# Softmax-weight rounding shared between the Vector and GpSimd engines, with the low-half pass of the split attention steps reordered

A Trainium2 kernel in raw Bass, reviewed for correctness before it was run.

## The reference

~~~python
import numpy as np
import jax
import jax.numpy as jnp
def _softmax(x, axis=-1):
    return jax.nn.softmax(x, axis=axis)
def _gelu(x):
    return jax.nn.gelu(x, approximate=True)
def _silu(x):
    return jax.nn.silu(x)
def _sigmoid(x):
    return jax.nn.sigmoid(x)
def _layernorm(x, axis=-1, eps=1e-05):
    m = jnp.mean(x, axis=axis, keepdims=True)
    v = jnp.var(x, axis=axis, keepdims=True)
    return (x - m) / jnp.sqrt(v + eps)
def _scatter_add(tgt, idx, src, axis=0):
    return tgt.at[idx].add(src)
def _segment_sum(src, seg, n):
    return jax.ops.segment_sum(src, seg, n)
kernel_name = 'mk_cond_seq_d1_seqx_r2_a3c5b6'
def setup_inputs(seed: int=0):
    np.random.seed(seed)
    _w = jnp.asarray
    def _rec_inputs():
        import jax
        import jax.numpy as jnp
        _rk = jax.random.key(seed)
        x = -0.0003482 + 1 * jax.random.normal(jax.random.fold_in(_rk, 1), (2, 2048, 576), jnp.float32)
        _lenS = 2048 - jax.random.randint(jax.random.fold_in(_rk, 7), (2,), 0, max(1, 2048 // 4) + 1, jnp.int32)
        _lenS2 = 2048 - jax.random.randint(jax.random.fold_in(_rk, 8), (2,), 0, max(1, 2048 // 4) + 1, jnp.int32)
        cond_1152 = 0.00257642 + 1.0011 * jax.random.normal(jax.random.fold_in(_rk, 11), (2, 576), jnp.float32)
        return (x, cond_1152)
    x, cond_1152 = _rec_inputs()
    def _L0_cond_setup():
        import jax, jax.numpy as jnp
        import numpy as np
        H = 576
        NH = 16
        HD = H // NH
        MLP = int(H * 4.0)
        EPS = 1e-06
        def _ln(z, scale=None):
            m = jnp.mean(z, axis=-1, keepdims=True)
            v = jnp.mean(jnp.square(z - m), axis=-1, keepdims=True)
            y = (z - m) * jax.lax.rsqrt(v + EPS)
            if scale is not None:
                y = y * scale
            return y
        key = jax.random.key(seed)
        ks = jax.random.split(key, 16)
        B, N = (16, 512)
        x = jax.random.normal(ks[0], (B, N, H), dtype=jnp.float32)
        c = jax.random.normal(ks[1], (B, H), dtype=jnp.float32)
        def xav(k, fan_in, fan_out):
            lim = np.sqrt(6.0 / (fan_in + fan_out))
            return jax.random.uniform(k, (fan_in, fan_out), jnp.float32, -lim, lim)
        w_mod = 0.02 * jax.random.normal(ks[2], (H, 6 * H), dtype=jnp.float32)
        b_mod = 0.02 * jax.random.normal(ks[3], (6 * H,), dtype=jnp.float32)
        w_qkv = xav(ks[4], H, 3 * H)
        b_qkv = jnp.zeros((3 * H,), jnp.float32)
        g_q = jnp.ones((HD,), jnp.float32)
        g_k = jnp.ones((HD,), jnp.float32)
        w_proj = xav(ks[5], H, H)
        b_proj = jnp.zeros((H,), jnp.float32)
        w1 = xav(ks[6], H, MLP)
        b1 = jnp.zeros((MLP,), jnp.float32)
        w2 = xav(ks[7], MLP, H)
        b2 = jnp.zeros((H,), jnp.float32)
        return dict(x=x, c=c, w_mod=w_mod, b_mod=b_mod, w_qkv=w_qkv, b_qkv=b_qkv, g_q=g_q, g_k=g_k, w_proj=w_proj, b_proj=b_proj, w1=w1, b1=b1, w2=w2, b2=b2)
    _L0_cond_all = _L0_cond_setup()
    _L0_cond_in = {k: v for k, v in _L0_cond_all.items() if k in ('w_mod', 'b_mod', 'w_qkv', 'b_qkv', 'g_q', 'g_k', 'w_proj', 'b_proj', 'w1', 'b1', 'w2', 'b2')}
    del _L0_cond_all
    return {'x': x, 'cond_1152': cond_1152, 'L0_cond_w_mod': _L0_cond_in['w_mod'], 'L0_cond_b_mod': _L0_cond_in['b_mod'], 'L0_cond_w_qkv': _L0_cond_in['w_qkv'], 'L0_cond_b_qkv': _L0_cond_in['b_qkv'], 'L0_cond_g_q': _L0_cond_in['g_q'], 'L0_cond_g_k': _L0_cond_in['g_k'], 'L0_cond_w_proj': _L0_cond_in['w_proj'], 'L0_cond_b_proj': _L0_cond_in['b_proj'], 'L0_cond_w1': _L0_cond_in['w1'], 'L0_cond_b1': _L0_cond_in['b1'], 'L0_cond_w2': _L0_cond_in['w2'], 'L0_cond_b2': _L0_cond_in['b2']}
def reference(x, cond_1152, L0_cond_w_mod, L0_cond_b_mod, L0_cond_w_qkv, L0_cond_b_qkv, L0_cond_g_q, L0_cond_g_k, L0_cond_w_proj, L0_cond_b_proj, L0_cond_w1, L0_cond_b1, L0_cond_w2, L0_cond_b2):
    import jax
    import jax.numpy as jnp
    def _L0_cond_ref(x, c, w_mod, b_mod, w_qkv, b_qkv, g_q, g_k, w_proj, b_proj, w1, b1, w2, b2):
        import jax, jax.numpy as jnp
        import numpy as np
        H = 576
        NH = 16
        HD = H // NH
        MLP = int(H * 4.0)
        EPS = 1e-06
        def _ln(z, scale=None):
            m = jnp.mean(z, axis=-1, keepdims=True)
            v = jnp.mean(jnp.square(z - m), axis=-1, keepdims=True)
            y = (z - m) * jax.lax.rsqrt(v + EPS)
            if scale is not None:
                y = y * scale
            return y
        B, N, _ = x.shape
        mod = jax.nn.swish(c) @ w_mod + b_mod
        sh_msa, sc_msa, g_msa, sh_mlp, sc_mlp, g_mlp = jnp.split(mod, 6, axis=1)
        xn = _ln(x) * (1 + sc_msa[:, None, :]) + sh_msa[:, None, :]
        qkv = xn @ w_qkv + b_qkv
        qkv = qkv.reshape(B, N, 3, NH, HD).transpose(2, 0, 3, 1, 4)
        q, k, v = (qkv[0], qkv[1], qkv[2])
        q = _ln(q, g_q)
        k = _ln(k, g_k)
        attn = jax.nn.softmax(jnp.einsum('bhqd,bhkd->bhqk', q, k) * HD ** (-0.5), axis=-1)
        o = jnp.einsum('bhqk,bhkd->bhqd', attn, v)
        o = o.transpose(0, 2, 1, 3).reshape(B, N, H) @ w_proj + b_proj
        x = x + g_msa[:, None, :] * o
        xn2 = _ln(x) * (1 + sc_mlp[:, None, :]) + sh_mlp[:, None, :]
        h = jax.nn.gelu(xn2 @ w1 + b1, approximate=True)
        x = x + g_mlp[:, None, :] * (h @ w2 + b2)
        return x
    x = _L0_cond_ref(x, cond_1152, L0_cond_w_mod, L0_cond_b_mod, L0_cond_w_qkv, L0_cond_b_qkv, L0_cond_g_q, L0_cond_g_k, L0_cond_w_proj, L0_cond_b_proj, L0_cond_w1, L0_cond_b1, L0_cond_w2, L0_cond_b2)
    return x
_drawn_inputs = setup_inputs
def setup_inputs(seed=0):
    import zlib
    import numpy as np
    out = dict(_drawn_inputs(seed))
    spreads = {'L0_cond_b_qkv': (0.0, 0.33),
     'L0_cond_g_q': (1.0, 0.6),
     'L0_cond_g_k': (1.0, 0.6),
     'L0_cond_b_proj': (0.0, 0.289),
     'L0_cond_b1': (0.0, 0.361),
     'L0_cond_b2': (0.0, 0.329)}
    factors = {'L0_cond_b_mod': 4.309}
    for name, (base, spread) in spreads.items():
        noise = np.random.default_rng([zlib.crc32(name.encode()), seed]).standard_normal(out[name].shape)
        drawn = base * np.exp(spread * noise) if base else spread * noise
        out[name] = jnp.asarray(drawn.astype(out[name].dtype))
    for name, factor in factors.items():
        out[name] = (out[name] * factor).astype(out[name].dtype)
    return out
~~~

## The kernel before

This version passed the check below.

Parts that the change does not touch are left out, as marked.

~~~python
import concourse.bass as bass
import numpy as np
from concourse import mybir
from collections import namedtuple
from contextlib import ExitStack
F32 = mybir.dt.float32
F16 = mybir.dt.float16
F32R = mybir.dt.float32r
BF16 = mybir.dt.bfloat16
I32 = mybir.dt.int32
ALU = mybir.AluOpType
ACT = mybir.ActivationFunctionType
AX = mybir.AxisListType
B, N, H = 2, 2048, 576
NH = 16
HD = H // NH
MLP = 4 * H
EPS = 1e-6
P = 128
KF = H // P
KT = H - KF * P
KC = KF + 1
CH = 512
TPC = CH // P
NCH = N // CH
NT = N // P
GH = 4
NG = NH // GH
GW = GH * HD
QK = 2 * GH
RW = HD + 1
HP = P // 2
SW = 3 * HD + 1
SP = 112
FT = MLP // P
HALF = H // 2
WS = 64.0
STEPS = NT // 2
UNITS = GH * NCH
LAG = 3
NP = 4
WHOLE = 4
SPLIT = (0, 5, 6, 7)
SPLITS = len(SPLIT)
VL = HP
VW = VL + RW
SAFE = 64.0
OT = 2
OS = 2 * 16
def bcast(ap, axis, n):
    v = ap.unsqueeze(axis)
    shape = list(v.shape)
    shape[axis] = n
    return v.broadcast_to(shape)
class Start:
    AHEAD = 2
    SLICED = KC + 1
    COLS = 3 * GW
    def __init__(self, nc, ctx, keep, place, ps, wq, xhi, x, c, w_mod, b_mod, w_qkv, b_qkv, g_q, g_k, b2, gates_dram):
        sb = lambda n, s, d, at: place("st_" + n, s, d, at)
        sem = lambda n: ctx.enter_context(nc.semaphore("st_" + n))
# ... lines 62 to 161 left out
    def gains(self, dve):
# ... lines 163 to 167 left out
        nc.vector.tensor_reduce(bound[:, 0:1], keep.gain[:, :], AX.X, ALU.max,
                                apply_absolute_value=True).then_inc(self.gain_step, 1)
        dve.wait_ge(self.gain_step, 2)
        nc.vector.tensor_scalar(bound[:, 1:2], bound[:, 0:1], float(HD), SAFE, ALU.mult, ALU.is_gt).then_inc(self.gain_step, 1)
# ... lines 172 to 256 left out
    def centre_word(self, pool, n, i):
# ... lines 258 to 262 left out
        pool.wait_ge(self.w_mean, m + 1)
        pool.tensor_tensor(heads, heads, bcast(self.lone_mean[:, :], 2, HD), ALU.subtract).then_inc(self.w_centred, 1)
    def high_word(self, act, n, i):
        cols, word, wq = self.group_cols(self.AHEAD + n), self.word[n][i], self.wq
# ... lines 267 to 277 left out
    def low_word(self, dve, n, i):
# ... lines 279 to 286 left out
        last.then_inc(self.w_low, 1)
def split_products(xhi, xlo, w, tokens, cols, bias=True):
    for k in range(KF):
        yield xhi[:, k, tokens], w[:, k, cols]
# ... lines 291 to 297 left out
def attention_mlp(nc, keep, place, x, c, w_mod, b_mod, w_qkv, b_qkv, g_q, g_k, b2, sums_dram, den_dram, rden_dram, mods_dram, out, halves,
                  w_proj, b_proj, w1, b1, w2, gates_dram):
    with ExitStack() as ctx:
        sem = lambda n: ctx.enter_context(nc.semaphore("at_" + n))
        xf = x.rearrange("b n h -> (b n) h")
        GROUPS = B * NG
        TILES = (GROUPS - 1) * NT
        STATS_IN, RSTD_IN, HATS_IN = NG - 4, NG - 3, NG - 2
        LATE_FROM = 9
        HOLE = 11 * P
        SINGLES_FROM = 4
        single_msq = sem('single_msq')
        EPS_BY_POOL = range(UNITS // 2 + 2, UNITS + 2)
        HAT_GROUPS, HAT_FIRST, HAT_TRIPLES, HAT_SPLIT = (HATS_IN, HATS_IN + 1), (0, 6, 10), (5, 3), 3
        PARTS = ((0, 0, 4, 2, 0), (1, 0, 4, 4, 1), (2, 0, 2, 5, 2), (2, 2, 4, 6, 3), (3, 0, 1, 7, 4), (3, 1, 2, 8, 4), (3, 2, 3, 9, 5), (3, 3, 4, 10, 5))
        RAWS, STORED = 10, (4, 4, 2, 2, 2, 2)
# ... lines 314 to 346 left out
        ps = ctx.enter_context(nc.psum_tensor("at_ps", [P, 8, 512], F32))
# ... lines 348 to 351 left out
        def tile_bank(X, c0, c1):
            return tile_pair[:, bass.ds((X % 2) * CH + c0, c1 - c0)]
        x_loaded = [sem("x_loaded0"), sem("x_loaded1")]
        stats_ready, mv_ready, var_ready, rstd_ready, y_ready = sem("stats"), sem("mv"), sem("var"), sem("rstd"), sem("y")
        xt_ready, aff_ready, xhi_ready, xlo_ready = sem("xt"), sem("aff"), sem("xhi"), sem("xlo")
        qkv_ready, raw_ready = sem("qkv"), sem("raw")
        sq_ready, ssq_ready, msq_ready, hrstd_ready = sem("sq"), sem("ssq"), sem("msq"), sem("hrstd")
        yn_ready, yg_ready, high_ready, low_ready = sem("yn"), sem("yg"), sem("high"), sem("low")
        tq_stored = [sem(f"tq_stored{n}") for n in range(len(STORED))]
        scores_ready, exp_done, pv_done = sem("scores"), sem("exp"), sem("pv")
        half_ready, oT_ready, oT_stored = sem("half"), sem("oT"), sem("oT_stored")
        pr_ready, low_p_ready, low_p_used = sem("pr"), sem("low_p"), sem("low_p_used")
        v_blank, v_high, head_ready = sem("v_blank"), sem("v_high"), sem("head")
        t_mm, t_sq, t_ssq, t_msq, t_rstd, t_yn, t_yg, t_high, t_low, t_stored = (
            sem("t_" + n) for n in ("mm", "sq", "ssq", "msq", "rstd", "yn", "yg", "high", "low", "stored"))
        n_loaded, n_stats, n_mv, n_var, n_rstd = (sem("n_" + n) for n in ("loaded", "stats", "mv", "var", "rstd"))
        n_rows, n_hole, n_scaled, n_hat, n_hi, n_lo, n_turned = (
            sem("n_" + n) for n in ("rows", "hole", "scaled", "hat", "hi", "lo", "turned"))
        w_loaded, w_high, w_low, w_stored = sem("w_loaded"), sem("w_high"), sem("w_low"), sem("w_stored")
        SLICED = NG
        SLICES = Mlp.SLICES
# ... lines 373 to 377 left out
        g_scores, g_max, g_diag, g_row, g_done = sem("g_scores"), sem("g_max"), sem("g_diag"), sem("g_row"), sem("g_done")
        ends = Ends(t_mm, t_yn, t_stored, scores_ready, pv_done, exp_done, oT_ready, oT_stored)
        start = Start(nc, ctx, keep, place, ps, wq, xhi, x, c, w_mod, b_mod, w_qkv, b_qkv, g_q, g_k, b2, gates_dram)
        rest = Mlp(nc, ctx, keep, place, ps, ends, x, sums_dram, den_dram, rden_dram, out, halves, b1, gates_dram)
        hole, hole_later = [qkT[(HATS_IN + 1) % 2], qkT[HATS_IN % 2], qkT[HATS_IN % 2]], [start.later[HATS_IN % 2], start.later[1 - HATS_IN % 2], start.later[1 - HATS_IN % 2]]
        hat_hi, hat_lo = ([t[:, e, HOLE:N] for t in hole] for e in range(2))
        hat_rows = [[t[:, e:e + 2, at:at + HALF] for t, e, at in zip(hole_later, es, (HOLE // 2, c, HOLE // 2))] for es, c in (((2, 4, 2), 0), ((4, 4, 4), HALF))]
        scale_row, shift_row = hat_rows
        halved = lambda ap: ap.rearrange("p (a n) -> p a n", a=2)
        def split_number(U, s):
            return U * SPLITS + SPLIT.index(s)
        def hat_in(G, u):
            if G not in HAT_GROUPS or not isinstance(u, int) or not 1 <= u <= 3 * HAT_TRIPLES[G - HATS_IN]:
                return None
            k, phase = divmod(u - 1, 3)
            area = 2 if G > HATS_IN else int(k >= HAT_SPLIT)
            return phase, (HAT_FIRST[2] if G > HATS_IN else 0) + 2 * k, area
        def hat_lowered(G, u):
            found = hat_in(G, u)
            return None if found is None or found[0] == 0 else found[1] + found[0] - 1
        block = ctx.enter_context(nc.Block())
        @block.sync
        def _(sp):
# ... lines 401 to 434 left out
            def store_sums(G, u):
                U = G * UNITS + u
# ... lines 437 to 449 left out
            def unit(G, u):
                U = G * UNITS + u
# ... lines 452 to 454 left out
                if G in HAT_GROUPS and u == 0:
                    sp.wait_ge(scores_ready, G * UNITS * STEPS)
                    both = start.later[G % 2][:, 2:6, HOLE // 2:HOLE // 2 + HALF]
                    sp.dma_start(both, bcast(mods_dram.rearrange("v (a n) -> (v a) n", a=2), 0, P)).then_inc(n_rows, 16)
                    load_hat(hat_in(G, 1)[1])
                if G == HATS_IN and u == LATE_FROM:
                    sp.wait_ge(scores_ready, (G * UNITS + UNITS // 2) * STEPS)
                    for i, row in enumerate((scale_row[1], shift_row[1])):
                        sp.dma_start(row, bcast(mods_dram.rearrange("v (a n) -> (v a) n", a=2)[2 * i:2 * i + 2], 0, P)).then_inc(n_rows, 16)
# ... lines 464 to 471 left out
                if G == 1 and u == 0:
                    sp.wait_ge(scores_ready, UNITS * STEPS)
                    sp.wait_ge(start.w_loaded, 16 * 8)
                    start.load_words(sp, 1)
# ... lines 476 to 508 left out
            for G in range(GROUPS):
                for u in range(UNITS):
                    unit(G, u)
            store_sums(GROUPS - 1, UNITS - 1)
            sp.wait_ge(oT_stored, OS * (GROUPS * UNITS + OT))
            rest.sync(sp)
        @block.gpsimd
        def _(pool):
            def head(Hh):
                part, h, a = (Hh // GH) % 2, Hh % GH, Hh % 2
                if Hh == 0:
                    pool.wait_ge(raw_ready, RAWS)
                    pool.wait_ge(v_blank, 1)
                if Hh >= 2:
                    pool.wait_ge(low_p_used, split_number((Hh - 1) * NCH - 1, STEPS - 1) + 1)
                pieces = [(slice(part * NT + 2 * s0, part * NT + 2 * s1), slice(2 * j, 2 * (j + s1 - s0)))
                          for s0, s1, j in ((0, 1, 0), (STEPS - LAG, STEPS, 1))]
                for rows, at in pieces:
                    pool.tensor_copy(v16[:, a, at, 0:RW], v32[:, rows, h, :])
                for rows, at in pieces:
                    last = pool.tensor_copy(vr[:, a, at, 0:RW], v32[:, rows, h, :])
                last.then_inc(v_high, 1)
                pool.wait_ge(v_high, Hh + 1)
                for rows, at in pieces:
                    last = pool.tensor_tensor(vr[:, a, at, VL:VL + HD], v32[:, rows, h, 0:HD], vr[:, a, at, 0:HD].bitcast(F32), ALU.subtract)
                last.then_inc(head_ready, 1)
            def tile_power(X):
                if X in EPS_BY_POOL:
                    pool.wait_ge(t_ssq, X + 1)
                    pool.tensor_tensor(tssq[:, 1, :], tssq[:, 0, :], keep.head_eps[:, 0:QK], ALU.add).then_inc(t_msq, 1)
                pool.wait_ge(t_msq, X + 1)
                pool.tensor_tensor(tssq[:, 1, :], tssq[:, 1, :], keep.power[:, 0:QK], ALU.pow).then_inc(t_rstd, 1)
            def rstd_of(t):
                pool.wait_ge(mv_ready, t + 1)
                pool.tensor_tensor(rstd[:, 0, :], mv[:, :, 1], keep.eps[:, 0:TPC], ALU.add).then_inc(var_ready, 1)
                pool.wait_ge(var_ready, t + 1)
# ... lines 545 to 588 left out
            for U in range(GROUPS * UNITS):
# ... lines 590 to 595 left out
                if (G in HAT_GROUPS and u == 0) or (G == HATS_IN and u == LATE_FROM):
                    n = 2 if G > HATS_IN else int(u == LATE_FROM)
                    pool.wait_ge(n_rows, 16 * (1, 3, 4)[n])
                    if n < 2:
                        pool.memset(hat_lo[n][:, H:KC * P], 1.0)
                    pool.tensor_scalar(scale_row[n], scale_row[n], 1.0, None, ALU.add).then_inc(n_hole, 1)
                if U + 1 < TILES:
                    tile_power(U + 1)
                if start.slice_at(G, u):
                    start.centre_word(pool, *start.slice_at(G, u))
                if G == GROUPS - 1:
                    rest.gpsimd_early(pool, u)
                if u % NCH == 2 and U // NCH + 1 < B * NH:
                    head(U // NCH + 1)
            rest.gpsimd(pool)
        @block.scalar
        def _(act):
            def tile_high(X):
                act.wait_ge(t_yg, X + 1)
                act.wait_ge(t_stored, 16 * X + 16)
                act.copy(tstk[:, :, 1:1 + HD], txc[:, :, :]).then_inc(t_high, 1)
            def tile_high_again():
# ... lines 618 to 636 left out
            def unit(G, u, sliced=False):
                U = G * UNITS + u
                at_end = isinstance(u, int) and u == UNITS - 1
                first = isinstance(u, int) and U == 0
                X = U + 1
                tail, fresh = G < GROUPS - 1, G < GROUPS - 2 or (G == GROUPS - 2 and not at_end)
                row = (G % 2) * NT if at_end else ((G + 1) % 2) * NT + u + 1
                for s in range(STEPS):
                    n = U * STEPS + s
                    act.wait_ge(scores_ready, n + 1)
                    if (not first or s >= NP) and (s - NP) % STEPS in SPLIT:
                        act.wait_ge(low_p_ready, split_number(U - (s < NP), (s - NP) % STEPS) + 1)
                    elif not first or s >= NP:
                        act.wait_ge(pv_done, n + 1 - NP + 1)
                    elif s == 0:
                        act.wait_ge(start.gates_stored, 16 * 3 * B)
                    act.activation(p[:, s % NP, :], ps[:, 2 * (s % 2):2 * (s % 2) + 2, :].rearrange("p a n -> p (a n)"),
                                   ACT.Exp).then_inc(exp_done, 1)
                    if tail and s == 2:
                        tile_high(U)
# ... lines 657 to 797 left out
        def _(dve):
# ... lines 799 to 810 left out
                nc.vector.tensor_tensor(txc[:, 0:GH, :], txc[:, 0:GH, :], bcast(keep.gain[:, :], 1, GH), ALU.mult).then_inc(t_yg, 1)
            def tile_low(X):
                dve.wait_ge(t_high, 2 * X + 2)
                for e, at in ((0, 1 + HD), (GH, 1 + 2 * HD)):
                    last = nc.vector.tensor_tensor(tstk[:, e:e + GH, at:at + HD], txc[:, e:e + GH, :], tstk[:, e:e + GH, 1:1 + HD], ALU.subtract)
                last.then_inc(t_low, 1)
            def word_lower(i):
                dve.wait_ge(w_high, i + 1)
                nc.vector.scalar_tensor_tensor(out=word_lo, in0=word, scalar=WS, in1=word_hi, op0=ALU.mult, op1=ALU.subtract).then_inc(w_low, 1)
            def split_p(U, s, first):
                n = split_number(U, s)
                a, k = SPLIT.index(s) % 2, SPLIT.index(s)
                slot = s % NP
                if not (first and k < 2):
                    behind = (U, SPLIT[k - 2]) if k >= 2 else (U - 1, SPLIT[k - 2])
                    dve.wait_ge(pv_done, behind[0] * STEPS + behind[1] + 2)
                nc.vector.tensor_copy(pr[:, a, :], p[:, slot, :]).then_inc(pr_ready, 1)
                if not first:
                    dve.wait_ge(low_p_used, n - SPLITS + 1)
                dve.wait_ge(pr_ready, n + 1)
                nc.vector.tensor_tensor(rest_of_p[:, k, :], p[:, slot, :], pr[:, a, :].bitcast(F32), ALU.subtract).then_inc(low_p_ready, 1)
            def keep_sums(U):
                bank = bass.ds(((U + 1) % 2) * CH, CH)
                dve.wait_ge(low_p_used, U * SPLITS)
                dve.wait_ge(pv_done, U * STEPS + 1)
                dve.wait_ge(oT_stored, (U + 1) * OS)
                nc.vector.tensor_copy(oT[:, :], acc[HP:HP + RW, bank]).then_inc(half_ready, 1)
                dve.wait_ge(half_ready, U)
                nc.vector.tensor_tensor(oT[:, :], acc[0:RW, bank], oT[:, :], ALU.add).then_inc(oT_ready, 1)
            def stats_row(G, u, s):
                half = UNITS // 2
                if G == STATS_IN and isinstance(u, int) and u >= half and s in (4, 5):
                    return 2 * (u - half)
                if isinstance(u, int) and s in (0, 1) and half < G * UNITS + u <= UNITS:
                    return 2 * (G * UNITS + u - half) - 1
                return None
            def hat_scaled(n, r):
# ... lines 848 to 851 left out
                nc.vector.scalar_tensor_tensor(out=halved(xy[:, 0:H]), in0=halved(xy[:, 0:H]), scalar=nmv[:, r, 0:1], in1=scale_row[n],
                                               op0=ALU.subtract, op1=ALU.mult).then_inc(n_scaled, 1)
            def hat_shifted(n, r):
                dve.wait_ge(n_scaled, r + 1)
                nc.vector.scalar_tensor_tensor(out=halved(xy[:, 0:H]), in0=halved(xy[:, 0:H]), scalar=nrstd[:, 1, r:r + 1], in1=shift_row[n],
                                               op0=ALU.mult, op1=ALU.add).then_inc(n_hat, 1)
            def hat_lower(n, r):
                dve.wait_ge(n_hi, r + 1)
                nc.vector.tensor_tensor(hat_lo[n][:, 0:H], xy[:, 0:H], hat_hi[n][:, 0:H], ALU.subtract).then_inc(n_lo, 1)
            def unit(G, u, sliced=False):
                U = G * UNITS + u
                at_end = isinstance(u, int) and u == UNITS - 1
                first = isinstance(u, int) and U == 0
                X = U + 1
                tail, fresh = G < GROUPS - 1, G < GROUPS - 2 or (G == GROUPS - 2 and not at_end)
                for s in range(STEPS):
                    n = U * STEPS + s
                    dve.wait_ge(exp_done, n + 3)
                    if s in SPLIT:
                        split_p(U, s, first)
                    if tail and s == 1:
                        tile_normal(U)
                    if tail and s == 3:
                        tile_low(U)
                    if s == 4 and start.slice_at(G, u):
                        start.sum_word(dve, *start.slice_at(G, u))
                    if s == 5 and start.slice_at(G, u, 1):
                        start.low_word(dve, *start.slice_at(G, u, 1))
                    if fresh and s == 4:
                        tile_sum(X)
                    if s == 4 and not first:
                        keep_sums(U)
                    r = stats_row(G, u, s)
# ... lines 885 to 948 left out
            def low_x(t, k):
                n, rows = t * KC + k, P if k < KF else KT
                dve.wait_ge(xhi_ready, n + 1)
                nc.vector.tensor_tensor(xlo[0:rows, k, t * CH:(t + 1) * CH], aff[0:rows, n % 2, :],
                                        xhi[0:rows, k, t * CH:(t + 1) * CH], ALU.subtract).then_inc(xlo_ready, 1)
            def sum_of(m):
                t, i0, i1 = PARTS[m][0:3]
# ... lines 956 to 1043 left out
            for G in range(GROUPS):
                with dve.If(dve_unsafe > 0):
                    with dve.Fori(0, GH * NT) as n:
                        g, h, i = G * GH * NT + n, n // NT, n % NT
                        dve.wait_ge(g_scores, g + 1)
                        nc.vector.tensor_reduce(nmax[:, 0:1], ps[:, 0:NCH, :].rearrange("p a n -> p (a n)"), AX.X, ALU.max,
                                                negate=True).then_inc(g_max, 1)
                        dve.wait_ge(g_max, g + 2)
                        nc.vector.tensor_scalar(diag[:, :], keep.ident16[:, :], nmax[:, 0:1], None, ALU.mult).then_inc(g_diag, 1)
# ... lines 1053 to 1056 left out
                sliced = min(max(SLICES - (G - SLICED) * UNITS, 0), UNITS) if G >= SLICED else 0
                if G <= HAT_GROUPS[1] or G == GROUPS - 1:
                    for u in range(UNITS - 1):
                        unit(G, u)
                elif sliced in (0, UNITS):
                    with dve.Fori(0, UNITS - 1) as u:
                        unit(G, u, sliced > 0)
                else:
                    with dve.Fori(0, sliced) as u:
                        unit(G, u, True)
                    for u in range(sliced, UNITS - 1):
                        unit(G, u)
                unit(G, UNITS - 1, sliced == UNITS)
            keep_sums(GROUPS * UNITS)
            rest.vector(dve)
        @block.tensor
        def _(pe):
            def scores(G, U, h, qc, s):
                pe.wait_ge(exp_done, U * STEPS + s + 1)
                qk = qkT[G % 2]
                keys = P if s < WHOLE else HP
                for a in range(2):
                    for c in range(0, P, keys):
                        key = (2 * s + a) * P + c
                        last = nc.tensor.matmul(ps[c:c + keys, 2 * (s % 2) + a, :], qk[0:SW, GH + h, key:key + keys],
                                                qk[0:SW, h, qc * CH:(qc + 1) * CH], start=True, stop=True)
                last.then_inc(scores_ready, 1)
            def bank_of(U):
                return slice((U % 2) * CH, (U % 2 + 1) * CH)
            def sums(U, s):
                G, h = U // UNITS, U % UNITS // NCH
                pe.wait_ge(exp_done, U * STEPS + s + 3)
                for a in range(2):
                    last = nc.tensor.matmul(acc[a * HP:a * HP + RW, bank_of(U)], v32[:, (G % 2) * NT + 2 * s + a, h, :], p[:, s % NP, a * CH:(a + 1) * CH],
                                            start=False, stop=False, skip_group_check=True)
                last.then_inc(pv_done, 1)
            def sums_high(U, s):
                Hh, k = U // NCH, SPLIT.index(s)
                if U % NCH == 0:
                    pe.wait_ge(head_ready, Hh + 1)
                pe.wait_ge(pr_ready, split_number(U, s) + 1)
                for a in range(2):
                    last = nc.tensor.matmul(acc[0:VW, bank_of(U)], vr[:, Hh % 2, 2 * k + a, :], pr[:, k % 2, a * CH:(a + 1) * CH],
                                            start=(s == 0 and a == 0), stop=False, skip_group_check=True)
                last.then_inc(pv_done, 1)
            def sums_low(U, s):
                Hh, k = U // NCH, SPLIT.index(s)
                pe.wait_ge(low_p_ready, split_number(U, s) + 1)
                for a in range(2):
                    last = nc.tensor.matmul(acc[a * HP:a * HP + RW, bank_of(U)], v16[:, Hh % 2, 2 * k + a, 0:RW], rest_of_p[:, k, a * CH:(a + 1) * CH],
                                            start=False, stop=(s == STEPS - 1), skip_group_check=True)
                last.then_inc(low_p_used, 1)
            def tile_products(X, t, G, some):
                ops = list(split_products(xhi, xlo, wq, slice(t * P, (t + 1) * P), slice(None)))
                g, count = G % NG, len(ops)
                if some.start == 0:
                    if t == 0 and G in (1, 2, 3):
                        pe.wait_ge(*((start.low, 2) if G == 1 else (start.w_low, start.SLICED * (G - 1))))
                    if X >= 2:
                        pe.wait_ge(t_yn, X)
# ... lines 1117 to 1146 left out
            def first_product():
                def one(l, r, k, first=False, last=False):
                    nc.tensor.matmul(mm_bank(0)[:, 0:3 * GW], l[:, k, 0:P], r[:, 0:3 * GW], start=first, stop=last)
                for k in range(KF):
# ... lines 1151 to 1196 left out
            def attend(G, u):
# ... lines 1198 to 1200 left out
                for s in range(STEPS):
# ... lines 1202 to 1209 left out
                    scores(G, U, h, qc, s)
                    if s == LAG:
                        pe.wait_ge(oT_ready, U - 1 + OT)
                        sums_high(U, 0)
                    elif s > LAG:
                        sums(U, s - LAG)
                    elif U:
                        sums_high(U - 1, s - LAG + STEPS)
                    if s == WHOLE and U:
                        for t in SPLIT[1:]:
                            sums_low(U - 1, t)
                    if s == WHOLE + 1:
                        sums_low(U, 0)
                    if fresh and s < 2 and U:
                        tile_products(U + 1, 0 if at_end else u + 1, G + (2 if at_end else 1), range(7 * s, 7 * s + 7))
                    if G == GROUPS - 1:
                        rest.tensor_early(pe, u, s)
            for G in range(GROUPS):
                with pe.If(pe_unsafe > 0):
                    with pe.Fori(0, GH * NT) as n:
# ... lines 1230 to 1234 left out
                        else:
                            pe.wait_ge(t_stored, 16 * G * NT + 16)
                            pe.wait_ge(t_yn, G * UNITS + 1)
                        pe.wait_ge(exp_done, G * UNITS * STEPS + 2)
                        pe.wait_ge(g_max, g + 1)
                        for c in range(NCH):
                            last = nc.tensor.matmul(ps[:, c, :], qkT[G % 2][0:RW, bass.ds(h, 1), bass.ds(i * P, P)].rearrange("p a n -> p (a n)"),
                                                    qkT[G % 2][0:RW, bass.ds(GH + h, 1), c * CH:(c + 1) * CH].rearrange("p a n -> p (a n)"),
                                                    start=True, stop=True)
                        last.then_inc(g_scores, 1)
                        pe.wait_ge(g_diag, g + 1)
                        nc.tensor.matmul(row_bank(G)[0:1, 0:P], keep.ones16[:, 0:1], diag[:, :], start=True, stop=True).then_inc(g_row, 1)
                    pe.wait_ge(g_done, (G + 1) * GH * NT)
                    pe.nop()
                for u in range(UNITS):
                    attend(G, u)
            for s in SPLIT[1:]:
                sums_high(GROUPS * UNITS - 1, s)
            for s in SPLIT[1:]:
                sums_low(GROUPS * UNITS - 1, s)
            rest.tensor(pe)
def head_rows(k):
    f, end = k * P, min((k + 1) * P, H)
    while f < end:
        h, d = f // HD, f % HD
        heads = (end - f) // HD if d == 0 else 0
        width = heads * HD if heads else min(HD - d, end - f)
        yield f - k * P, f - k * P + width, h, max(heads, 1)
# ... lines 1263 to 1265 left out
class Mlp:
    UNITS_DONE = B * NG * UNITS
    TILES = (B * NG - 1) * NT
    CHUNKS = B * NCH
    DW = NH * N // P
    SLICES = KC + 1 + KC * (MLP // H) + FT
    DEN_IN, INVERT_IN = 12, 14
    MULTIPLY_IN, LOW_IN = ({u: k for k, u in enumerate(at)} for at in ((1, 3, 4, 5, 7), (2, 4, 5, 6, 8)))
    SUMS_AT = {2: 2, 4: 3, 5: 4}
    HIGH_IN = MULTIPLY_IN
    PROJECT_IN = {9 + i: i for i in range(TPC)}
    PROJECT_AT = (None, (0, 5), (5, 10), (10, 14), None, None, None, None)
    NORMAL_IN = {10 + i: i for i in range(TPC)}
    TURN_IN = 14
    TURN_AT, AFFINE_AT, LOW_X_AT = ({s: k for k, s in enumerate(at)} for at in ((0, 1, 3, 4, 6), (1, 2, 4, 5, 7), (2, 3, 5, 6)))
    MULTIPLY_AT, HIGH_AT, LOW_AT = ({f + at: k for k, f in enumerate((1, 4, 8, 11, 14))} for at in (0, 1, 2))
    LATE = 4
    WITH_DOWN = ((0, 1), (2, 3), (4,), ())
    def __init__(self, nc, ctx, keep, place, ps, ends, x, sums_dram, den_dram, rden_dram, out, halves, b1, gates_dram):
        sb = lambda n, s, d, at: place("ml_" + n, s, d, at)
        sem = lambda n: ctx.enter_context(nc.semaphore("ml_" + n))
# ... lines 1287 to 1348 left out
    def load_sums(self, sp, J, ks):
        for k in ks:
# ... lines 1351 to 1354 left out
            for side in self.sides(k):
                sp.dma_start(self.slot[side:side + rows, k % 2, 0, :],
                             self.sums_dram[J:J + 1, k * P:k * P + rows, :].rearrange("c d t -> (c d) t")).then_inc(loaded, 16)
                for p0, p1, h, heads in head_rows(k):
                    den = self.rden_dram[J:J + 1, h:h + heads, :].rearrange("c h t -> (c h) t")
                    sp.dma_start(self.slot[side + p0:side + p1, k % 2, 2, :], bcast(den, 1, (p1 - p0) // heads)).then_inc(loaded, 16)
    def load_x(self, sp, J):
        sp.wait_ge(self.stored, 16 * J if J else 16)
# ... lines 1363 to 1389 left out
    def sync_early(self, sp, u):
        ends = self.ends
        if u == 0:
            sp.wait_ge(ends.t_mm, self.TILES)
            sp.wait_ge(ends.t_stored, 16 * self.TILES + 16)
            sp.wait_ge(ends.scores_ready, (self.UNITS_DONE - UNITS) * STEPS)
            sp.wait_ge(self.rden_stored, 16)
            self.load_sums(sp, 0, (0, 1))
            self.load_wp(sp)
        if u == 1:
            sp.wait_ge(ends.pv_done, (self.UNITS_DONE - UNITS) * STEPS + 1)
            self.load_x(sp, 0)
            sp.dma_start(self.gates[:, :, :, :].rearrange("p b v n -> p (b v n)"), bcast(self.gates_dram, 0, P)).then_inc(self.gates_loaded, 16)
# ... lines 1403 to 1411 left out
    def sync(self, sp):
        def store(J):
            sp.wait_ge(self.out_ready, TPC * (J + 1))
            sp.dma_start(self.outf[J * CH:(J + 1) * CH, :].rearrange("(i p) n -> p i n", p=P),
                         self.x1[:, (J % 2) * TPC:(J % 2 + 1) * TPC, :]).then_inc(self.stored, 16)
        sp.wait_ge(self.ends.pv_done, self.UNITS_DONE * STEPS + 1)
        self.load_den(sp, 1)
        self.load_w2(sp)
# ... lines 1420 to 1444 left out
    def gpsimd(self, pool):
        pool.wait_ge(self.gates_loaded, 16)
        for J in range(self.CHUNKS):
# ... lines 1448 to 1452 left out
            if J == 0:
                pool.wait_ge(self.ends.pv_done, self.UNITS_DONE * STEPS + 1)
            pool.wait_ge(self.y_ready, J + 1)
            for i in range(TPC):
# ... lines 1457 to 1496 left out
    def multiply_o(self, dve, J, k):
        dve.wait_ge(self.held_loaded[k % 2], 16 * (self.per_chunk[k % 2] * J + self.so_far[k]))
        self.nc.vector.tensor_tensor(self.total(k), self.total(k), self.slot[:, k % 2, 2, :], ALU.mult).then_inc(self.o_ready, 1)
    def low_o(self, dve, J, k):
        rows = P if k < KF else KT
        dve.wait_ge(self.ohi_ready, J * KC + k + 1)
        self.nc.vector.tensor_tensor(self.olo[0:rows, k, :], self.total(k)[0:rows, :], self.ohi[0:rows, k, :], ALU.subtract).then_inc(self.olo_ready, 1)
    def invert_den(self, dve, b):
        dve.wait_ge(self.den_loaded, 16 * (b + 1))
# ... lines 1506 to 1553 left out
    def low_x(self, dve, J, k):
        dve.wait_ge(self.xhi_ready, J * KC + k + 1)
        self.nc.vector.tensor_tensor(self.xlo[:, k, :], self.aff[:, k % 2, :], self.xhi[:, k, :], ALU.subtract).then_inc(self.xlo_ready, 1)
    def vector(self, dve):
        nc, keep = self.nc, self.keep
# ... lines 1559 to 1561 left out
        def last_residual(J, i, r):
            for half in range(2):
                cols = slice(half * HALF, (half + 1) * HALF)
                row, part = self.x1[:, (J % 2) * TPC + i, cols], self.part[:, i % 2, cols]
                dve.wait_ge(self.pair_ready, r + half + 1)
                nc.vector.tensor_tensor(part, self.pair(i)[:, half, :], self.gates[:, J // NCH, 1, cols], ALU.mult).then_inc(self.pair_taken, 1)
                dve.wait_ge(self.pair_taken, r + half + 1)
                nc.vector.tensor_tensor(row, row, part, ALU.add).then_inc(self.out_ready, 1)
# ... lines 1570 to 1591 left out
        def hidden(J, f):
# ... lines 1593 to 1595 left out
            dve.wait_ge(self.hhi_ready, m + 1)
            nc.vector.tensor_tensor(self.hlo[:, f, :], self.g32[:, f % 2, :], self.hhi[:, f, :], ALU.subtract).then_inc(self.hlo_ready, 1)
        def down(J, r0, turn):
            dve.wait_ge(self.x1b_ready, J + 1)
# ... lines 1600 to 1652 left out
    def tensor(self, pe):
        nc, keep, ends = self.nc, self.keep, self.ends
        def by_token(i, r, ops, awaited=None):
# ... lines 1656 to 1658 left out
            for n, (l, w) in enumerate(ops):
                if awaited is not None and n % 3 == 0 and n // 3 >= FT - self.LATE:
                    pe.wait_ge(self.hlo_ready, awaited + n // 3 + 1)
                for half in range(2):
# ... lines 1663 to 1671 left out
        def up(J):
            pe.wait_ge(self.xlo_ready, KC * (J + 1) + 1)
            cols = lambda f: slice(f * P, (f + 1) * P)
            def tails(closing, opening):
                for f in closing + opening:
                    side = slice((f % 2) * KT, (f % 2 + 1) * KT)
                    last = nc.tensor.matmul(self.up_bank(f), self.w1[side, 8, cols(f)], self.xlo[side, KF, :], start=f in opening, stop=f in closing)
                    if f in closing:
                        last.then_inc(self.up_ready, 1)
            def whole(f, first):
                ops = list(split_products(self.xhi, self.xlo, self.w1, slice(0, CH), cols(f), bias=False))[:-1]
                for n, (xs, w) in enumerate(ops):
# ... lines 1684 to 1686 left out
            if J == 0:
                pe.wait_ge(self.w1_loaded, 16 * 6)
                pe.wait_ge(ends.exp_done, self.UNITS_DONE * STEPS + 2)
            for f in range(0, FT - 2, 4):
                m = J * FT + f
# ... lines 1692 to 1711 left out
        def down(J, r0, turn):
            pe.wait_ge(self.w2_loaded, 16 * 2)
            pe.wait_ge(self.hlo_ready, FT * (J + 1) + 2 - (0 if turn else self.LATE))
            for i in range(TPC):
                t = slice(i * P, (i + 1) * P)
                if not turn and i == TPC - 1:
                    last_tile(i, r0 + i, t)
                    continue
                awaited = FT * J + 2 if not turn and i == 0 else None
                by_token(i, r0 + i, ((l, w) for f in range(FT) for l, w in (
                    (self.hhi[:, f, t], self.w2s[:, 0, f, :]), (self.hhi[:, f, t], self.w2s[:, 1, f, :]), (self.hlo[:, f, t], self.w2s[:, 0, f, :]))), awaited)
# ... lines 1723 to 1730 left out
class Keep:
    def __init__(self, ctx, nc):
        sb = lambda n, s, d: ctx.enter_context(nc.sbuf_tensor(n, s, d))
# ... lines 1734 to 1743 left out
def dit_block(nc, x, c, w_mod, b_mod, w_qkv, b_qkv, g_q, g_k, w_proj, b_proj, w1, b1, w2, b2, out, o_dram, gates_dram):
    sums_dram = nc.dram_tensor("head_sums", (B * NCH, H, CH), F32, kind="Internal").ap()
    den_dram = nc.dram_tensor("head_den", (B * NCH, NH, CH), F32, kind="Internal").ap()
    rden_dram = nc.dram_tensor("head_rden", (B * NCH, NH, CH), F32, kind="Internal").ap()
    mods_dram = nc.dram_tensor("mod_rows", (2, H), F32, kind="Internal").ap()
    halves = Halves(nc.dram_tensor("w_proj_halves", (2, H + 1, H), F16, kind="Internal").ap(),
                    nc.dram_tensor("w1_halves", (2, H, MLP), F16, kind="Internal").ap(),
                    nc.dram_tensor("w2_halves", (2, MLP, H), F16, kind="Internal").ap())
    with ExitStack() as ctx:
        keep = Keep(ctx, nc)
        def place(name, shape, dtype, at):
            with ExitStack() as one:
                if at:
                    one.enter_context(nc.sbuf_tensor(name + "_below", [P, at // 4], F32))
                return one.enter_context(nc.sbuf_tensor(name, shape, dtype))
        attention_mlp(nc, keep, place, x, c, w_mod, b_mod, w_qkv, b_qkv, g_q, g_k, b2, sums_dram, den_dram, rden_dram, mods_dram, out, halves,
                      w_proj, b_proj, w1, b1, w2, gates_dram)
_INS = ["x", "cond_1152"] + ["L0_cond_" + n for n in
        ("w_mod", "b_mod", "w_qkv", "b_qkv", "g_q", "g_k", "w_proj", "b_proj", "w1", "b1", "w2", "b2")]
def kernel(**inputs):
# ... lines 1764 to 1768 left out
    for name in _INS:
        a = _np.ascontiguousarray(inputs[name])
        arrays[f"in_{name}"] = a
        args.append(nc.dram_tensor(f"in_{name}", a.shape, mybir.dt.from_np(a.dtype), kind="ExternalInput").ap())
    out = nc.dram_tensor("out_0", (B, N, H), F32, kind="ExternalOutput").ap()
    o_dram = nc.dram_tensor("attention_out", (B, N, H), F32, kind="Internal").ap()
    gates_dram = nc.dram_tensor("gates_row", (B * 3 * H,), F32, kind="Internal").ap()
# ... lines 1776 to 1778 left out
~~~

## The change

In each attention unit, four of the eight steps (0, 5, 6, 7) split the softmax weights `p` into a rounded fp32r part `pr` and a low part `rest_of_p`. The change takes load off the Vector engine at the crowded end of the unit: GpSimd now rounds steps 5 and 6, under its own semaphore `pr_by_pool`, while Vector keeps rounding steps 0 and 7. The low parts are computed in a new order, `LOW_ORDER = (0, 5, 7, 6)`, with step 6 deferred to step 0 of the next unit. All counts that ScalarE, TensorE and GpSimd wait on follow that order.

~~~diff
--- before.py
+++ after.py
@@ -41,8 +41,10 @@
 NP = 4
 WHOLE = 4
 SPLIT = (0, 5, 6, 7)
 SPLITS = len(SPLIT)
+LOW_ORDER = (0, 5, 7, 6)
+BY_POOL = (5, 6)
 VL = HP
 VW = VL + RW
 SAFE = 64.0
 OT = 2
@@ -359,9 +361,9 @@
         yn_ready, yg_ready, high_ready, low_ready = sem("yn"), sem("yg"), sem("high"), sem("low")
         tq_stored = [sem(f"tq_stored{n}") for n in range(len(STORED))]
         scores_ready, exp_done, pv_done = sem("scores"), sem("exp"), sem("pv")
         half_ready, oT_ready, oT_stored = sem("half"), sem("oT"), sem("oT_stored")
-        pr_ready, low_p_ready, low_p_used = sem("pr"), sem("low_p"), sem("low_p_used")
+        pr_ready, pr_by_pool, low_p_ready, low_p_used = sem("pr"), sem("pr_by_pool"), sem("low_p"), sem("low_p_used")
         v_blank, v_high, head_ready = sem("v_blank"), sem("v_high"), sem("head")
         t_mm, t_sq, t_ssq, t_msq, t_rstd, t_yn, t_yg, t_high, t_low, t_stored = (
             sem("t_" + n) for n in ("mm", "sq", "ssq", "msq", "rstd", "yn", "yg", "high", "low", "stored"))
         n_loaded, n_stats, n_mv, n_var, n_rstd = (sem("n_" + n) for n in ("loaded", "stats", "mv", "var", "rstd"))
@@ -384,9 +386,19 @@
         hat_rows = [[t[:, e:e + 2, at:at + HALF] for t, e, at in zip(hole_later, es, (HOLE // 2, c, HOLE // 2))] for es, c in (((2, 4, 2), 0), ((4, 4, 4), HALF))]
         scale_row, shift_row = hat_rows
         halved = lambda ap: ap.rearrange("p (a n) -> p a n", a=2)
         def split_number(U, s):
-            return U * SPLITS + SPLIT.index(s)
+            return U * SPLITS + LOW_ORDER.index(s)
+        def rounded(engine, U, s):
+            if s in BY_POOL:
+                engine.wait_ge(pr_by_pool, U * len(BY_POOL) + BY_POOL.index(s) + 1)
+            else:
+                engine.wait_ge(pr_ready, U * (SPLITS - len(BY_POOL)) + (1 if s else 0) + 1)
+        def pr_free(engine, U, s, first):
+            k = SPLIT.index(s)
+            if not (first and k < 2):
+                behind = (U, SPLIT[k - 2]) if k >= 2 else (U - 1, SPLIT[k - 2])
+                engine.wait_ge(pv_done, behind[0] * STEPS + behind[1] + 2)
         def hat_in(G, u):
             if G not in HAT_GROUPS or not isinstance(u, int) or not 1 <= u <= 3 * HAT_TRIPLES[G - HATS_IN]:
                 return None
             k, phase = divmod(u - 1, 3)
@@ -519,9 +531,9 @@
                 if Hh == 0:
                     pool.wait_ge(raw_ready, RAWS)
                     pool.wait_ge(v_blank, 1)
                 if Hh >= 2:
-                    pool.wait_ge(low_p_used, split_number((Hh - 1) * NCH - 1, STEPS - 1) + 1)
+                    pool.wait_ge(low_p_used, (Hh - 1) * NCH * SPLITS)
                 pieces = [(slice(part * NT + 2 * s0, part * NT + 2 * s1), slice(2 * j, 2 * (j + s1 - s0)))
                           for s0, s1, j in ((0, 1, 0), (STEPS - LAG, STEPS, 1))]
                 for rows, at in pieces:
                     pool.tensor_copy(v16[:, a, at, 0:RW], v32[:, rows, h, :])
@@ -531,8 +543,12 @@
                 pool.wait_ge(v_high, Hh + 1)
                 for rows, at in pieces:
                     last = pool.tensor_tensor(vr[:, a, at, VL:VL + HD], v32[:, rows, h, 0:HD], vr[:, a, at, 0:HD].bitcast(F32), ALU.subtract)
                 last.then_inc(head_ready, 1)
+            def round_p(U, s):
+                pool.wait_ge(exp_done, U * STEPS + s + 3)
+                pr_free(pool, U, s, U == 0)
+                pool.tensor_copy(pr[:, SPLIT.index(s) % 2, :], p[:, s % NP, :]).then_inc(pr_by_pool, 1)
             def tile_power(X):
                 if X in EPS_BY_POOL:
                     pool.wait_ge(t_ssq, X + 1)
                     pool.tensor_tensor(tssq[:, 1, :], tssq[:, 0, :], keep.head_eps[:, 0:QK], ALU.add).then_inc(t_msq, 1)
@@ -604,8 +620,10 @@
                 if start.slice_at(G, u):
                     start.centre_word(pool, *start.slice_at(G, u))
                 if G == GROUPS - 1:
                     rest.gpsimd_early(pool, u)
+                for s in BY_POOL:
+                    round_p(U, s)
                 if u % NCH == 2 and U // NCH + 1 < B * NH:
                     head(U // NCH + 1)
             rest.gpsimd(pool)
         @block.scalar
@@ -816,20 +834,17 @@
                 last.then_inc(t_low, 1)
             def word_lower(i):
                 dve.wait_ge(w_high, i + 1)
                 nc.vector.scalar_tensor_tensor(out=word_lo, in0=word, scalar=WS, in1=word_hi, op0=ALU.mult, op1=ALU.subtract).then_inc(w_low, 1)
-            def split_p(U, s, first):
-                n = split_number(U, s)
-                a, k = SPLIT.index(s) % 2, SPLIT.index(s)
-                slot = s % NP
-                if not (first and k < 2):
-                    behind = (U, SPLIT[k - 2]) if k >= 2 else (U - 1, SPLIT[k - 2])
-                    dve.wait_ge(pv_done, behind[0] * STEPS + behind[1] + 2)
-                nc.vector.tensor_copy(pr[:, a, :], p[:, slot, :]).then_inc(pr_ready, 1)
+            def round_p(U, s, first):
+                pr_free(dve, U, s, first)
+                nc.vector.tensor_copy(pr[:, SPLIT.index(s) % 2, :], p[:, s % NP, :]).then_inc(pr_ready, 1)
+            def low_p(U, s, first):
+                k = SPLIT.index(s)
+                rounded(dve, U, s)
                 if not first:
-                    dve.wait_ge(low_p_used, n - SPLITS + 1)
-                dve.wait_ge(pr_ready, n + 1)
-                nc.vector.tensor_tensor(rest_of_p[:, k, :], p[:, slot, :], pr[:, a, :].bitcast(F32), ALU.subtract).then_inc(low_p_ready, 1)
+                    dve.wait_ge(low_p_used, (U - 1) * SPLITS + LOW_ORDER.index(s) + 1)
+                nc.vector.tensor_tensor(rest_of_p[:, k, :], p[:, s % NP, :], pr[:, k % 2, :].bitcast(F32), ALU.subtract).then_inc(low_p_ready, 1)
             def keep_sums(U):
                 bank = bass.ds(((U + 1) % 2) * CH, CH)
                 dve.wait_ge(low_p_used, U * SPLITS)
                 dve.wait_ge(pv_done, U * STEPS + 1)
@@ -866,10 +881,17 @@
                 tail, fresh = G < GROUPS - 1, G < GROUPS - 2 or (G == GROUPS - 2 and not at_end)
                 for s in range(STEPS):
                     n = U * STEPS + s
                     dve.wait_ge(exp_done, n + 3)
-                    if s in SPLIT:
-                        split_p(U, s, first)
+                    if s == STEPS - 1:
+                        low_p(U, 5, first)
+                        round_p(U, 7, first)
+                        low_p(U, 7, first)
+                    if s == 0:
+                        if not first:
+                            low_p(U - 1, 6, u == 1 and G == 0 if isinstance(u, int) else False)
+                        round_p(U, 0, first)
+                        low_p(U, 0, first)
                     if tail and s == 1:
                         tile_normal(U)
                     if tail and s == 3:
                         tile_low(U)
@@ -1066,8 +1088,9 @@
                         unit(G, u, True)
                     for u in range(sliced, UNITS - 1):
                         unit(G, u)
                 unit(G, UNITS - 1, sliced == UNITS)
+            low_p(GROUPS * UNITS - 1, 6, False)
             keep_sums(GROUPS * UNITS)
             rest.vector(dve)
         @block.tensor
         def _(pe):
@@ -1093,9 +1116,9 @@
             def sums_high(U, s):
                 Hh, k = U // NCH, SPLIT.index(s)
                 if U % NCH == 0:
                     pe.wait_ge(head_ready, Hh + 1)
-                pe.wait_ge(pr_ready, split_number(U, s) + 1)
+                rounded(pe, U, s)
                 for a in range(2):
                     last = nc.tensor.matmul(acc[0:VW, bank_of(U)], vr[:, Hh % 2, 2 * k + a, :], pr[:, k % 2, a * CH:(a + 1) * CH],
                                             start=(s == 0 and a == 0), stop=False, skip_group_check=True)
                 last.then_inc(pv_done, 1)
@@ -1103,9 +1126,9 @@
                 Hh, k = U // NCH, SPLIT.index(s)
                 pe.wait_ge(low_p_ready, split_number(U, s) + 1)
                 for a in range(2):
                     last = nc.tensor.matmul(acc[a * HP:a * HP + RW, bank_of(U)], v16[:, Hh % 2, 2 * k + a, 0:RW], rest_of_p[:, k, a * CH:(a + 1) * CH],
-                                            start=False, stop=(s == STEPS - 1), skip_group_check=True)
+                                            start=False, stop=(s == LOW_ORDER[-1]), skip_group_check=True)
                 last.then_inc(low_p_used, 1)
             def tile_products(X, t, G, some):
                 ops = list(split_products(xhi, xlo, wq, slice(t * P, (t + 1) * P), slice(None)))
                 g, count = G % NG, len(ops)
@@ -1215,9 +1238,9 @@
                         sums(U, s - LAG)
                     elif U:
                         sums_high(U - 1, s - LAG + STEPS)
                     if s == WHOLE and U:
-                        for t in SPLIT[1:]:
+                        for t in LOW_ORDER[1:]:
                             sums_low(U - 1, t)
                     if s == WHOLE + 1:
                         sums_low(U, 0)
                     if fresh and s < 2 and U:
@@ -1249,9 +1272,9 @@
                 for u in range(UNITS):
                     attend(G, u)
             for s in SPLIT[1:]:
                 sums_high(GROUPS * UNITS - 1, s)
-            for s in SPLIT[1:]:
+            for s in LOW_ORDER[1:]:
                 sums_low(GROUPS * UNITS - 1, s)
             rest.tensor(pe)
 def head_rows(k):
     f, end = k * P, min((k + 1) * P, H)
~~~

## The check

The check is the build for the chip, then a run in the instruction-level simulator with its race detector on. The run must end, and the outputs must be finite and agree with the reference within bounds. The ways it can end:

A. it passes
B. a data race: two accesses to the same memory (SBUF, PSUM or DRAM) that nothing orders, a PSUM bank conflict among them
C. a semaphore race: a wait that different increments can meet, or an increment or clear that is not ordered with a wait and can change what the wait sees
D. deadlock or hang: instructions wait on each other for ever, whether the build finds the cycle, the simulator stops, or the run times out
E. NaN or inf turns up in an output or on the way
F. wrong values: finite, but they differ from the reference by more than the check allows
G. a read of memory that was never written or still holds another tile's data, or an access out of bounds
H. the build refuses the kernel: no space, an operand or instruction that the hardware rules do not allow, or a check of the builder such as low-precision accumulation
I. the chip stops the program with an error

## The review, before the run

**Count of `low_p_ready`.** Vector issues `low_p(U, 0)` at s=0, `low_p(U, 5)` and `low_p(U, 7)` at s=7, and `low_p(U, 6)` at s=0 of U+1 or after the loop. This is 0, 5, 7, 6, as `LOW_ORDER.index` counts it. ScalarE waits for 4U+1 before exp(U,4). Before exp(U+1, 1), (2) and (3) it waits for 4U+2, 4U+4 and 4U+3. Each count covers the Vector read of the `p` slot it is about to overwrite. GpSimd's reads of slots 1 and 2 are covered too, because `low_p` first waits on `pr_by_pool`.

**Count of `low_p_used`.** TensorE issues (U,0) at s=5, then 5, 7, 6 at s=4 of U+1, which is the same order. The wait `(U - 1) * SPLITS + LOW_ORDER.index(s) + 1` names the previous use of that `rest_of_p` slot. The head wait `(Hh - 1) * NCH * SPLITS` equals the old value.

**`pr_ready` and `pr_by_pool`.** Each has one producer and two increments per unit. The waits are 2U+1 and 2U+2, so no count is ambiguous.

**`pr[0]` (steps 0, 6).** GpSimd writes step 6 after `pr_free` has seen pv(U,0). Vector's read in `low_p(U, 0)` is now on another engine. It is ordered through exp(U,6), which follows ScalarE's wait for `low_p_ready` 4U+1 at exp(U,4). Vector's next write in `round_p(U+1, 0)` follows `low_p(U, 6)` in program order and pv(U,6).

**`pr[1]` (steps 5, 7).** GpSimd writes step 5 after pv(U-1,7) and exp(U,5). Exp(U,3) had already waited for `low_p(U-1, 7)`. Vector's step 7 follows its own `low_p(U, 5)` and pv(U,5).

**First and last unit.** `u == 1 and G == 0 if isinstance(u, int) else False` parses as intended and is true only for unit 0's deferred low part. `low_p(GROUPS * UNITS - 1, 6, False)` runs before the last `keep_sums`. It needs `low_p_used` 508, which TensorE reaches at s=4 of unit 127. `rest.sync` starts after the final sums are stored, so its loads cannot overtake the deferred read.

**Waiting cycles.** `low_p(U, 5)` at s=7 needs GpSimd, which needs exp(U,5) and pv(U-1,7); TensorE issues the latter at s=2 of U. `low_p(U, 6)` needs pv(U,0), from s=3 of U. Exp(U+1,2) waits for it, but Vector issues it after exp(U+1,0) only. `keep_sums` at s=4 comes after it. No cycle is visible.

**Least trusted: GpSimd's position in its own queue.** `round_p(U, 5)` stands behind `tile_power(U + 1)`, `centre_word` and `rest.gpsimd_early`. `tile_power` waits on `t_msq` for tile U+1. For tiles in `EPS_BY_POOL` only `t_ssq` (Vector, s=4) is needed, which is safe. For the others the epsilon add is in code not shown. If Vector does that add at s=5 or 6, all is well. If it does it at s=7 after `low_p(U, 5)`, Vector and GpSimd wait on each other. The same question holds for the statistics `gpsimd_early` awaits in the last group. `tile_normal` needs the result at s=1 of the next unit, so an add before s=7 is likely.

**Tail overlay.** `rest.gpsimd` waits for the final `pv_done`, which no longer implies that `low_p(127, 6)` has read `p` slot 2 and `pr[0]`. A scratch buffer placed over those would race. Nothing shown places one there.

**PSUM.** `start` stays on step 0, and `stop` moves to the new last low product. Banks and the `oT_ready` gate are unchanged. The skill's PSUM page says GpSimd cannot touch PSUM; both `p` and `pr` are matmul operands in SBUF.

**Build and numerics.** GpSimd already writes fp32r in `head`. The low part is `p` minus whatever was rounded, so only summation order changes. One more semaphore should fit.

A 0.70, B 0.06, C 0.02, D 0.15, E 0.01, F 0.02, G 0.01, H 0.02, I 0.01

Forecast: A.

## The result

The version failed with a data race.

~~~text
RaceCondition: Single-core race (core 0)
WRITE(at_pr) without proper synchronization with prior op READ(at_pr) which is DVE instruction #206, but this WRITE is only synchronized with DVE instructions through #205.
Prior Instruction I-7415 : DVE TensorTensor wait:S[at_pr_by_pool]>=1 out=[dt.bfloat16@at_rest_of_p_set+1024:[[4096, 128], [1, 1024]]] in=[dt.float32@at_p_set+1024:[[4096, 128], [1, 1024]], dt.float32@at_pr_set+1024:[[2048, 128], [1, 1024]]] op=AluOpType.subtract  update:S[at_low_p]++1
Current Instruction I-7417 : DVE TensorCopy wait:S[at_pv]>=7 out=[dt.float32r@at_pr_set+1024:[[2048, 128], [1, 1024]]] in=[dt.float32@at_p_set+3072:[[4096, 128], [1, 1024]]]  update:S[at_pr]++1
~~~

## The repair

A later version passed the same check. Against the failing version:

~~~diff
--- before.py
+++ after.py
@@ -392,18 +392,19 @@
             if s in BY_POOL:
                 engine.wait_ge(pr_by_pool, U * len(BY_POOL) + BY_POOL.index(s) + 1)
             else:
                 engine.wait_ge(pr_ready, U * (SPLITS - len(BY_POOL)) + (1 if s else 0) + 1)
         def pr_free(engine, U, s, first):
             k = SPLIT.index(s)
             if not (first and k < 2):
                 behind = (U, SPLIT[k - 2]) if k >= 2 else (U - 1, SPLIT[k - 2])
                 engine.wait_ge(pv_done, behind[0] * STEPS + behind[1] + 2)
+                engine.wait_ge(low_p_ready, split_number(*behind) + 1)
         def hat_in(G, u):
             if G not in HAT_GROUPS or not isinstance(u, int) or not 1 <= u <= 3 * HAT_TRIPLES[G - HATS_IN]:
                 return None
             k, phase = divmod(u - 1, 3)
             area = 2 if G > HATS_IN else int(k >= HAT_SPLIT)
             return phase, (HAT_FIRST[2] if G > HATS_IN else 0) + 2 * k, area
         def hat_lowered(G, u):
             found = hat_in(G, u)
             return None if found is None or found[0] == 0 else found[1] + found[0] - 1
~~~

## Why

The fault is a write-after-read on `pr[:, 1, :]` between two Vector instructions. At `s == STEPS - 1` the new code issues, back to back, `low_p(U, 5, first)`, `round_p(U, 7, first)` and `low_p(U, 7, first)`. Steps 5 and 7 have `SPLIT` indices 1 and 3, so both use `pr` slot 1. The first call reads the slot and the second overwrites it.

The message names this pair in unit 0. The earlier TensorTensor waits for `at_pr_by_pool` at 1, which is `0 * 2 + 0 + 1` for step 5. It reads `at_p` at 1024 (slot 5 % 4 = 1) and `at_pr` at 1024 (slot 1). The later TensorCopy reads `at_p` at 3072 (slot 7 % 4 = 3), writes `at_pr` at 1024 and waits for `at_pv` at 7. `pr_free` computes that 7 as `0 * 8 + 5 + 2`. So the pair is `low_p(0, 5)` followed by `round_p(0, 7)`.

Of the slot's two readers, that wait covers only TensorE's `sums_high(0, 5)`. TensorE reads it after `pr_by_pool` reaches 1, the same condition Vector's read waits for. TensorE's own wait on `low_p_ready` for `low_p(0, 5)` comes later, in `sums_low`, issued at `s == WHOLE` of the next unit. Nothing between the two Vector instructions waits for the read to complete, so the checker counts DVE as ordered through #205 while the read is #206. The output does not show which wait covers #205.

The earlier kernel had the same `pv_done` wait and passed. In `split_p`, each copy was followed by `dve.wait_ge(pr_ready, n + 1)`, a wait on the copy that Vector had just issued. Between the read for step 5 and the copy for step 7 came the copy for step 6 and the wait for its completion. That copy stands after the read in Vector's queue, so the wait covered the read as well. With two slots used in turn, every reuse had such a wait between. The change gave step 6's rounding to GpSimd, made step 5's wait `pr_by_pool`, and put the read and the overwrite side by side.

By the code, a second pair has the same shape. `low_p(U - 1, 6, …)` reads `pr` slot 0, and `round_p(U, 0, first)` overwrites it next, with only `pv_done` at 8U between. The output reports one race and does not name this pair.

The repair adds one line to `pr_free`: `engine.wait_ge(low_p_ready, split_number(*behind) + 1)`. For `round_p(0, 7)`, `behind` is (0, 5) and the wait is for 2, the increment that `low_p(0, 5)` makes on completion. For `round_p(U, 0)`, `behind` is (U-1, 6) and the wait is for 4(U-1) + 3 + 1 = 4U, which is `low_p(U - 1, 6)`. The read has finished before the write starts, so this cures the fault and does not merely quiet the check.

The same line also runs for GpSimd's steps 5 and 6, waiting for 4U-1 and 4U+1. Those were already ordered through ScalarE: exp(U, 3) and exp(U, 4) wait for exactly those counts, and GpSimd waits for exp(U, 5) and exp(U, 6). For them the line makes direct an order that held indirectly. A repair with the wait only on the Vector calls should also be enough (not run).

## On a chip

What is shown does not settle harm on the chip. The skill's VectorE page measures stale data for an unsynchronised read after a write on that engine, but gives no case of a write overtaking an earlier instruction's read. The Vector queue is FIFO and the copy also waits for TensorE, so the window may be small, but no page or run shows that it is closed.

## The review in hindsight

The review found both dangerous pairs and then closed them with the wrong argument: "Vector's step 7 follows its own `low_p(U, 5)` and pv(U,5)", and "Vector's next write in `round_p(U+1, 0)` follows `low_p(U, 6)` in program order and pv(U,6)". It took issue order on one engine as completion order. The pv(U,5) and pv(U,6) that it added cover TensorE's reads, not Vector's.

The diff held the warning. The removed `split_p` had `dve.wait_ge(pr_ready, n + 1)`, a Vector wait on a Vector increment. Asking which reads that wait had been covering would have shown that step 6's wait stood between step 5's read and step 7's overwrite, and that the new sequence has no wait on a Vector increment in that place. With only 0.06 on a race, the largest doubt went to deadlock through code not shown.

The cross-engine tracing of GpSimd's writes through ScalarE's waits was sound. The repair's extra GpSimd waits only make that order direct.

## What to carry to other kernels

When work moves from one engine to another, list the buffer reuses that the removed same-engine waits were protecting, including ones the waits were not written for. For each slot reused between two compute instructions of one engine (Vector, ScalarE or GpSimd), find an explicit drain in between, or a completed increment from the last reader, or, as in the earlier kernel on Vector, from a later compute instruction in that queue (not a nop or a DMA, whose increments alone do not show that earlier work is complete), that the overwriting instruction waits for, directly or through another engine; for such a pair, being earlier in the queue does not satisfy the race detector. Where two engines read the same slot, the next writer needs an order behind both of them, and a semaphore from one says nothing about the other unless that one has itself waited for it.
